# A change to a kernel

A Trainium2 kernel in raw Bass. Each change is traced through the code before it is run; then its result is given, and at the end why.

## The inputs

The reference program's inputs, by name, type and shape:

~~~text
x: float32 [8, 256, 128]
ctx_1024: float32 [8, 256, 128]
g_xattn: float32 [2]
g_ffn: float32 [2]
L0_xattn_Wq: float32 [128, 128]
L0_xattn_Wk: float32 [128, 128]
L0_xattn_Wv: float32 [128, 128]
L0_xattn_lambda_q1: float32 [4]
L0_xattn_lambda_q2: float32 [4]
L0_xattn_lambda_k1: float32 [4]
L0_xattn_lambda_k2: float32 [4]
L0_ffn_gate_w: float32 [128, 8]
L0_ffn_gate_b: float32 [8]
L0_ffn_w1: float32 [8, 128, 512]
L0_ffn_b1: float32 [8, 512]
L0_ffn_w2: float32 [8, 512, 128]
L0_ffn_b2: float32 [8, 128]
L1_xattn_ln_l_w: float32 [128]
L1_xattn_ln_l_b: float32 [128]
L1_xattn_ln_c_w: float32 [128]
L1_xattn_ln_c_b: float32 [128]
L1_xattn_Wq: float32 [128, 1024]
L1_xattn_Wkv: float32 [128, 2048]
L1_xattn_Wo: float32 [1024, 128]
L1_xattn_bo: float32 [128]
L1_ffn_W_lin: float32 [128, 128]
L1_ffn_b_lin: float32 [128]
L1_ffn_gate_w: float32 [8, 128]
L1_ffn_left: float32 [8, 128, 4]
L1_ffn_right: float32 [8, 4, 128]
~~~

## The kernel

This version passes the check below. Parts that the changes do not touch are left out, as marked.

~~~python
from contextlib import ExitStack
from math import exp
import concourse.bass as bass
from concourse import mybir
F32 = mybir.dt.float32
BF16 = mybir.dt.bfloat16
F16 = mybir.dt.float16
F32R = mybir.dt.float32r
ALU = mybir.AluOpType
ACT = mybir.ActivationFunctionType
AX = mybir.AxisListType
P = 128
BATCH, SEQ, DIM = 8, 256, 128
TILES = BATCH * SEQ // P
TPB = SEQ // P
BANK = 512
TPK = BANK // P
CHUNKS = TILES // TPK
EPS = 1e-5
SUBW, HEADS_A, HEADW_A = 4, 16, 8
ROWT, GROUPS = 4, 8
Q_PARTS = (0, 0, 0, 1, 1, 2)
K_PARTS = (0, 1, 2, 0, 1, 0)
PAIRS = len(Q_PARTS)
KROWS = PAIRS * SUBW
MROWS = 2
SLOTS = 3
VPARTS = 3
VCOLS = VPARTS * HEADW_A + 1
LAMBDA_INIT = 0.8
SCALE_A = SUBW ** -0.5
PRING = 8
LAG = 5
A_TILES = ROWT * GROUPS
B_TILES = 2 * GROUPS
QUARTER = 4
HALF = GROUPS // 2
LOADS = 2 * ROWT + 1
COMBINE_LINKS = 7
COMBINE_AT = 8
EXPERTS, CAP, FF = 8, 80, 512
FCH = FF // P
EROWS = EXPERTS * CAP
ECH = EROWS // P
EHALF = EROWS // 2
def lo_on_vector(b, k):
    if isinstance(b, int) and b == BATCH - 1:
        return k % 2 == 1
    return k % 4 == 3
LO_V = sum(lo_on_vector(0, t) for t in range(B_TILES))
LO_G = B_TILES - LO_V
WIDE, HEADS_B, HEADW_B = 1024, 16, 64
PAIRS_B = HEADS_B // 2
SCALE_B = HEADW_B ** -0.5
CLIP = 11.0
RING_B = 4
LAG_B = 2
HEADC_B = HEADW_B + 1
VMID_B, VLOW_B = HEADC_B, HEADC_B + HEADW_B
VCOLS_B = VLOW_B + HEADW_B
AHEAD_B = 2
JOBS_V = 4
V_AT = 2
RING_QK = 4
JOBS_FIRST = [("qk", 0)] + [("v", j) for j in range(JOBS_V)] + [("qk", 1)]
def jobs_with(m, last):
    jobs = [] if last and m + AHEAD_B >= PAIRS_B else [("qk", (m + AHEAD_B) % PAIRS_B, (m + AHEAD_B) // PAIRS_B)]
    if not last and 0 <= m - V_AT < JOBS_V:
        jobs.append(("v", m - V_AT, 1))
    return jobs
JOBS_B = sum(len(jobs_with(m, False)) for m in range(PAIRS_B))
assert JOBS_B % 2 == 0 and len(JOBS_FIRST) % 2 == 0
def job_count(b, m, last=False):
    return b * JOBS_B + (len(JOBS_FIRST) + sum(len(jobs_with(i, last)) for i in range(m)))
def jobs_for_pair(b, m, last=False):
    if m >= AHEAD_B:
        return job_count(b, m - AHEAD_B, last) + 1
    if isinstance(b, int) and b == 0:
        return JOBS_FIRST.index(("qk", m)) + 1
    return job_count(b - 1, PAIRS_B - AHEAD_B + m) + 1
RANK = 4
ER = EXPERTS * RANK
class Chain:
    def __init__(self, eng, sem):
        self.eng, self.sem, self.n, self.base = eng, sem, 0, 0
    def mark(self, ins):
        ins.then_inc(self.sem, 1)
        self.n += 1
    def follow(self):
        self.eng.wait_ge(self.sem, self.base + self.n)
    def link(self, ins):
        self.mark(ins)
        self.follow()
def batches(eng, step, chain=None, links=0):
    step(0, 0, 0, True, False)
    turns = (BATCH - 2) // SLOTS
    with eng.Fori(0, turns) as i:
        if chain:
            start, chain.base = chain.n, i * (SLOTS * links)
        for j in range(1, SLOTS + 1):
            step(i * SLOTS + j, j % SLOTS, i + j // SLOTS, False, False)
    if chain:
        assert chain.n - start == SLOTS * links
        chain.n, chain.base = start + turns * SLOTS * links, 0
    step(BATCH - 1, (BATCH - 1) % SLOTS, (BATCH - 1) // SLOTS, False, True)
def batch_pairs(eng, step, chain=None, links=0):
    step(0, 0, True, False)
    turns = (BATCH - 2) // 2
    with eng.Fori(0, turns) as i:
        if chain:
            start, chain.base = chain.n, i * (2 * links)
        for j in (1, 2):
            step(i * 2 + j, j % 2, False, False)
    if chain:
        assert chain.n - start == 2 * links
        chain.n, chain.base = start + turns * 2 * links, 0
    step(BATCH - 1, (BATCH - 1) % 2, False, True)
def build(nc, I, out):
    with ExitStack() as ctx:
        def sb(name, shape, dt=F32, scope=ctx):
            return scope.enter_context(nc.sbuf_tensor(name, shape, dt))
        def sem(name):
            return ctx.enter_context(nc.semaphore(name))
        ps = ctx.enter_context(nc.psum_tensor("ps", [P, 8, BANK], F32))
        BANK_A, BANK_B, BANK_O, BANK_M = (0, 1), (2, 4), 6, 7
        ROW_BANKS = (2, 3, 6, 7)
# ... lines 127 to 138 left out
        rstd = sb("rstd", [P, TILES])
        table_in = sb("table_in", [P, 1])
        cT = sb("cT", [P, TILES, P])
        w3 = sb("w3", [P, 3, DIM])
# ... lines 143 to 169 left out
        before = sb("before", [P, P], BF16)
        onesb = sb("onesb", [P, P], BF16)
        onesh = sb("onesh", [P, P], F16)
        attn0, ffn0 = ExitStack(), ExitStack()
        vp = sb("vp", [P, TILES, HEADS_A, VCOLS], BF16, attn0)
        qaug = [sb(f"qaug{i}", [P, GROUPS, SEQ], BF16, attn0) for i in range(SLOTS)]
        kaug = [sb(f"kaug{i}", [P, GROUPS, ROWT, SEQ], BF16, attn0) for i in range(SLOTS)]
        vbuf = [sb(f"vbuf{i}", [P, TPB, HEADS_A, VCOLS], BF16, attn0) for i in range(SLOTS)]
        nmax = [sb(f"nmax{i}", [P, TPB, ROWT, HALF], F32, attn0) for i in range(2)]
        mpart = [sb(f"mpart{i}", [P, TPB, ROWT, MROWS, HALF], BF16, attn0) for i in range(2)]
        mT = [sb(f"mT{i}", [ROWT * MROWS * HALF, SEQ], BF16, attn0) for i in range(2)]
        ov = sb("ov", [P, TPB * ROWT * 4, 2, HEADW_A], F32, attn0)
        rs = sb("rs", [P, TPB * ROWT * 4, 2], F32, attn0)
        early, loop_a = ExitStack(), ExitStack()
        xn = sb("xn", [P, TILES, DIM], F32, early)
        xT = sb("xT", [P, TILES, P], F32, early)
        qk32 = sb("qk32", [P, 2, TILES * P], F32, early)
        parts = sb("parts", [P, 2, 3, TILES * P], BF16, early)
        res = sb("res", [P, 2, BANK], F32, early)
        mfill = sb("mfill", [ROWT * MROWS * GROUPS, 2, BANK], BF16, early)
        v32 = sb("v32", [P, TILES, DIM], F32, early)
        vres = xn
        early.close()
        pexp = [sb(f"pexp{i}", [P, 2, TPB, SEQ], F32, loop_a) for i in range(PRING)]
        plo = [sb(f"plo{i}", [P, 2, TPB, SEQ], F16, loop_a) for i in range(PRING)]
        oraw = [sb(f"oraw{i}", [P, TPB * ROWT, 4, 2 * VCOLS], F32, loop_a) for i in range(SLOTS)]
        loop_a.close()
        attn0.close()
        w1 = sb("w1", [P, EXPERTS, FF], F32, ffn0)
        w2 = sb("w2", [P, EXPERTS * FCH, DIM], F32, ffn0)
        xn1 = sb("xn1", [P, TILES, DIM], F32, ffn0)
        xT1 = sb("xT1", [P, TILES, P], F32, ffn0)
        lg = sb("lg", [P, TILES, EXPERTS], F32, ffn0)
        ne = sb("ne", [P, TILES, EXPERTS], F32, ffn0)
        t16 = sb("t16", [P, TILES], F32, ffn0)
        gprob = sb("gprob", [P, TILES], F32, ffn0)
        mask = sb("mask", [P, EXPERTS, TILES], BF16, ffn0)
        upto = sb("upto", [P, EXPERTS, TILES], F32, ffn0)
        prior = sb("prior", [P, EXPERTS, TILES], BF16, ffn0)
        over = sb("over", [P, EXPERTS, TILES], F32, ffn0)
        place = sb("place", [P, TILES], F32, ffn0)
        onehot = [sb(f"onehot{i}", [P, EROWS], F32R, ffn0) for i in range(4)]
        diag = sb("diag", [P, TILES, P], F16, ffn0)
        place_row = sb("place_row", [P, TILES * P], F16, ffn0)
        onehotT = sb("onehotT", [P, ECH, TILES * P], BF16, ffn0)
        tokT = sb("tokT", [P, EROWS], F32, ffn0)
        xn1_high = sb("xn1_high", [P, TILES, DIM], F32R, ffn0)
        dispatch = ExitStack()
        xn1_low = sb("xn1_low", [P, TILES, DIM], F32R, dispatch)
        dispatch.close()
        hidden = sb("hidden", [P, EXPERTS * FCH, CAP], F32, ffn0)
        yT = sb("yT", [P, EROWS], F32, ffn0)
        yrow = sb("yrow", [P, ECH, P], F32, ffn0)
        ypart = sb("ypart", [P, 3, ECH, P], BF16, ffn0)
        yres = sb("yres", [P, ECH, P], F32, ffn0)
        ffn0.close()
        attn1 = ExitStack()
        xn2 = sb("xn2", [P, TILES, DIM], F32, attn1)
        latT = sb("latT", [P, TILES, P], F32, attn1)
        tok_b = [sb(f"tok_b{i}", [P, 2, SEQ], F32, attn1) for i in range(2)]
        tok_parts = [[sb(f"tok_parts{i}_{p}", [P, 2, SEQ], F32R, attn1) for p in range(2)] for i in range(2)]
        q_parts = [[sb(f"q_parts{i}_{p}", [P, 2, SEQ], F32R, attn1) for p in range(2)] for i in range(RING_QK)]
        k_parts = [[sb(f"k_parts{i}_{p}", [P, SEQ], F32R, attn1) for p in range(2)] for i in range(RING_QK)]
        v1 = [sb(f"v1_{i}", [P, TPB, HEADS_B, VCOLS_B], BF16, attn1) for i in range(2)]
        v1res = [sb(f"v1res{i}", [P, BANK], F32, attn1) for i in range(2)]
        pclip = [sb(f"pclip{i}", [P, TPB, 2, SEQ], F32, attn1) for i in range(RING_B)]
        pclo = [sb(f"pclo{i}", [P, TPB, 2, SEQ], F16, attn1) for i in range(RING_B)]
        rsum = [sb(f"rsum{i}", [P, TPB * 2], F32, attn1) for i in range(2)]
        on = [sb(f"on{i}", [P, TPB, 2, HEADW_B], F32, attn1) for i in range(2)]
        oT = [sb(f"oT{i}", [P, PAIRS_B, SEQ], F32, attn1) for i in range(2)]
        ysum = sb("ysum", [P, TPB, DIM], F32, attn1)
        wq_parts = [sb(f"wq_parts{p}", [P, WIDE], F32R, attn1) for p in range(2)]
        wkv_parts = [sb(f"wkv_parts{p}", [P, 2 * WIDE], F32R, attn1) for p in range(2)]
        attn1.close()
        ffn1 = ExitStack()
        xn3 = sb("xn3", [P, TILES, DIM], F32, ffn1)
        xT3 = sb("xT3", [P, TILES, P], F32, ffn1)
        lt = sb("lt", [P, TILES, EXPERTS + ER], F32, ffn1)
        sc = sb("sc", [P, TILES, EXPERTS], F32, ffn1)
        rest = sb("rest", [P, TILES, EXPERTS], F32, ffn1)
        cand = sb("cand", [P, TILES, EXPERTS], F32, ffn1)
        best = sb("best", [P, 2, TILES, EXPERTS], F32, ffn1)
        u16 = sb("u16", [P, TILES], F32, ffn1)
        tw = sb("tw", [P, TILES, ER], F32, ffn1)
        twT = sb("twT", [P, CHUNKS * P], F32, ffn1)
        base = sb("base", [P, TILES, DIM], F32, ffn1)
        ffn1.close()
        qk_dram = nc.dram_tensor("qk_dram", [2, ROWT, (KROWS + MROWS) * GROUPS, TILES * P], BF16).ap()
        ld_x, ld_c, ld_w, ld_small = sem("ld_x"), sem("ld_c"), sem("ld_w"), sem("ld_small")
        out_stored = sem("out_stored")
        dve_self, act_self, pool_self = sem("dve_self"), sem("act_self"), sem("pool_self")
        consts_ready = sem("consts_ready")
        var_ready, std_ready, xn_ready = sem("var_ready"), sem("std_ready"), sem("xn_ready")
        job_full, job_out = sem("job_full"), sem("job_out")
        qk_split = sem("qk_split")
        qk_first, qk_rest = sem("qk_first"), sem("qk_rest")
        fill_ready, slot_clear = sem("fill_ready"), sem("slot_clear")
        v_cast, v_split = sem("v_cast"), sem("v_split")
        lam_sum, lam_exp, coef_ready = sem("lam_sum"), sem("lam_exp"), sem("coef_ready")
        aug_loaded = [sem(f"aug_loaded{i}") for i in range(SLOTS)]
        m_loaded = [[sem(f"m_loaded{i}_{h}") for h in range(2)] for i in range(SLOTS)]
        a_full, a_used = sem("a_full"), sem("a_used")
        b_full, exp_done = sem("b_full"), sem("exp_done")
        lo_pool, lo_dve = sem("lo_pool"), sem("lo_dve")
        pv_done, o_saved = sem("pv_done"), sem("o_saved")
        m_split, m_turned, m_copied = sem("m_split"), sem("m_turned"), sem("m_copied")
        ld_ffn, ld_experts = sem("ld_ffn"), sem("ld_experts")
        ctx_var, ctx_std, cx_normed = sem("ctx_var"), sem("ctx_std"), sem("cx_normed")
        x1_ready, xn1_split = sem("x1_ready"), sem("xn1_split")
        ffn_consts = sem("ffn_consts")
        bT_full, bT_out = sem("bT_full"), sem("bT_out")
        xT_full, xT_out = sem("xT_full"), sem("xT_out")
        logits_full, logits_max, logits_exp = sem("logits_full"), sem("logits_max"), sem("logits_exp")
        mask_ready, rank_full = sem("mask_ready"), sem("rank_full")
        place_ready, diag_ready = sem("place_ready"), sem("diag_ready")
        onehot_ready, onehot_used = sem("onehot_ready"), sem("onehot_used")
        row_full, row_out, onehotT_ready = sem("row_full"), sem("row_out"), sem("onehotT_ready")
        tok_full, tok_out = sem("tok_full"), sem("tok_out")
        h_full, h_biased, h_ready = sem("h_full"), sem("h_biased"), sem("h_ready")
        y_full, y_biased, yrow_full, yrow_out, y_split = sem("y_full"), sem("y_biased"), sem("yrow_full"), sem("yrow_out"), sem("y_split")
        moe_full, moe_used = sem("moe_full"), sem("moe_used")
        ld_l1 = sem("ld_l1")
        ones1_ready = sem("ones1_ready")
        ctxT_full, ctxT_out = sem("ctxT_full"), sem("ctxT_out")
        batch_loaded = [sem(f"batch_loaded{i}") for i in range(2)]
        weights_split, tok_high, tok_split = sem("weights_split"), sem("tok_high"), sem("tok_split")
        proj_full, proj_high, proj_used = sem("proj_full"), sem("proj_high"), sem("proj_used")
        v1_mid, v1_split = sem("v1_mid"), sem("v1_split")
        s_full, s_exp, s_clip, s_low = sem("s_full"), sem("s_exp"), sem("s_clip"), sem("s_low")
        o_full, o_norm, oT_full, oT_out = sem("o_full"), sem("o_norm"), sem("oT_full"), sem("oT_out")
        out_full, out_used = sem("out_full"), sem("out_used")
        ld_f1, right_clear = sem("ld_f1"), sem("right_clear")
        w1T_full, w1T_out = sem("w1T_full"), sem("w1T_out")
        lt_full, lt_out = sem("lt_full"), sem("lt_out")
        sc_shifted, sc_exp, tw_ready = sem("sc_shifted"), sem("sc_exp"), sem("tw_ready")
        twT_full, twT_out = sem("twT_full"), sem("twT_out")
        base_full, base_out, base_added = sem("base_full"), sem("base_out"), sem("base_added")
        lin_full, lin_used = sem("lin_full"), sem("lin_used")
        block = ctx.enter_context(nc.Block())
        JOBS = [("w", 0)] + [(what, c) for c in range(CHUNKS) for what in ("cT", "xT", "q", "k", "v")]
        job_at = {job: n for n, job in enumerate(JOBS)}
        def hi_of(k):
            return pexp[k % PRING][:].bitcast(BF16).rearrange("p r n (t two) -> p r n t two", two=2)[:, :, :, :, 1]
        def clip_hi_of(m):
            return pclip[m % RING_B][:].bitcast(BF16).rearrange("p n r (t two) -> p n r t two", two=2)[:, :, :, :, 1]
        def proj_bank(n):
            return ps[:, (5, 7)[n % 2], :]
        def qk_pieces(n, pair):
            bank, slot = proj_bank(n), pair % RING_QK
            rows = [slice(HEADW_B * r, HEADW_B * (r + 1)) for r in range(2)]
            return [([q[rows[r], r, :] for q in q_parts[slot]], bank[rows[r], 0:SEQ]) for r in range(2)] + \
                   [([k[:] for k in k_parts[slot]], bank[:, SEQ:2 * SEQ])]
        def v_piece(par, j, at):
            t, half = divmod(j, 2)
            return v1[par][:, t, 8 * half:8 * half + 8, at:at + HEADW_B]
        def first_tokens(src):
            return src[:, 0:TPB, :].rearrange("p t n -> p (t n)")
        def by_head(bank):
            return bank.rearrange("p (h d) -> p h d", d=HEADW_B)
        def head_bank(k):
            return BANK_B[k % 2]
        @block.sync
        def _(sp):
            tok = lambda ap: ap.rearrange("b (t p) d -> p (b t) d", p=P)
            for c in range(CHUNKS):
                sp.dma_start(x[:, TPK * c:TPK * c + TPK, :], tok(I["x"])[:, TPK * c:TPK * c + TPK, :]).then_inc(ld_x, 16)
            for k, n in enumerate(("Wq", "Wk", "Wv")):
                sp.dma_start(w3[:, k, :], I["L0_xattn_" + n]).then_inc(ld_w, 16)
            sp.dma_start(cx[:], tok(I["ctx_1024"])).then_inc(ld_c, 16)
            for k, n in enumerate(("lambda_q1", "lambda_k1", "lambda_q2", "lambda_k2")):
                sp.dma_start(lam_in[:, k, :], I["L0_xattn_" + n].partition_broadcast(P)).then_inc(ld_small, 16)
            for k, n in enumerate(("g_xattn", "g_ffn")):
                sp.dma_start(gates[:, 2 * k:2 * k + 2], I[n].partition_broadcast(P)).then_inc(ld_small, 16)
            sp.dma_start(gate_w[:], I["L0_ffn_gate_w"]).then_inc(ld_ffn, 16)
            sp.dma_start(gate_b[:], I["L0_ffn_gate_b"].partition_broadcast(P)).then_inc(ld_ffn, 16)
            sp.dma_start(b1_in[:], I["L0_ffn_b1"].rearrange("e (c f) -> (e c) f", f=P)).then_inc(ld_ffn, 16)
            sp.dma_start(b2_in[:], I["L0_ffn_b2"]).then_inc(ld_ffn, 16)
            sp.dma_start(wq1[:], I["L1_xattn_Wq"]).then_inc(ld_l1, 16)
            sp.dma_start(wkv1[:], I["L1_xattn_Wkv"]).then_inc(ld_l1, 16)
            sp.dma_start(wo1[:], I["L1_xattn_Wo"].rearrange("(m p) d -> p m d", p=P)).then_inc(ld_l1, 16)
            for k, n in enumerate(("ln_l_w", "ln_l_b", "ln_c_w", "ln_c_b")):
                sp.dma_start(lnf[:, k:k + 1], I["L1_xattn_" + n].rearrange("(d o) -> d o", o=1)).then_inc(ld_l1, 16)
            sp.dma_start(bo1[:], I["L1_xattn_bo"].partition_broadcast(P)).then_inc(ld_l1, 16)
            sp.dma_start(wl_in[:], I["L1_ffn_W_lin"]).then_inc(ld_f1, 16)
            sp.dma_start(gw_in[:], I["L1_ffn_gate_w"]).then_inc(ld_f1, 16)
            sp.dma_start(gl[:, EXPERTS:].rearrange("p (e r) -> p e r", r=RANK),
                         I["L1_ffn_left"].rearrange("e d r -> d e r")).then_inc(ld_f1, 16)
            sp.wait_ge(right_clear, 1)
            for t in range(TPK):
                sp.dma_start(right[ER * t:ER * (t + 1), t, :], I["L1_ffn_right"].rearrange("e r o -> (e r) o")).then_inc(ld_f1, 16)
            sp.dma_start(blin[:], I["L1_ffn_b_lin"].partition_broadcast(P)).then_inc(ld_f1, 16)
            sp.wait_ge(fill_ready, 1)
            def store_fill(c, stored):
                for side in range(2):
                    sp.dma_start(qk_dram[side, :, KROWS * GROUPS:, BANK * c:BANK * c + BANK], mfill[:, side, :]).then_inc(stored, 16)
            store_fill(0, qk_first)
            def store_parts(cols, done, stored):
                for side, which in enumerate((Q_PARTS, K_PARTS)):
                    sp.wait_ge(qk_split, 2 * done - 1 + side)
                    for pair, part in enumerate(which):
                        rows = slice(pair * SUBW * GROUPS, (pair + 1) * SUBW * GROUPS)
                        sp.dma_start(qk_dram[side, :, rows, cols], parts[:, side, part, cols]).then_inc(stored, 16)
            store_parts(slice(0, BANK), 1, qk_first)
            sp.wait_ge(qk_first, 16 * 2 * (PAIRS + 1))
            sp.wait_ge(v_split, 1)
            def load_batch(b, s):
                for r in range(ROWT):
                    row = P // ROWT * r
                    for side, dst in enumerate((qaug[s][row:row + KROWS + MROWS, :, :],
                                                kaug[s][row:row + KROWS + MROWS, :, r, :])):
                        sp.dma_start(dst, qk_dram[side, r, :, bass.ds(b * SEQ, SEQ)].rearrange(
                            "(c g) t -> c g t", g=GROUPS)).then_inc(aug_loaded[s], 16)
                sp.dma_start(vbuf[s][:], vp[:, bass.ds(b * TPB, TPB), :, :]).then_inc(aug_loaded[s], 16)
            def m_rows(b, s, half):
                sp.wait_ge(m_copied, b * 2 + half + 1)
                for r in range(ROWT):
                    row = P // ROWT * r + KROWS
                    sp.dma_start(qaug[s][row:row + MROWS, HALF * half:HALF * half + HALF, :],
                                 mT[half][r * MROWS * HALF:(r + 1) * MROWS * HALF, :]).then_inc(m_loaded[s][half], 16)
            assert 2 * SEQ == BANK
            for b in range(2):
                sp.wait_ge(slot_clear, b + 1)
                load_batch(b, b)
            for c in range(1, CHUNKS):
                store_fill(c, qk_rest)
            store_parts(slice(BANK, TILES * P), CHUNKS, qk_rest)
            m_rows(0, 0, 0)
            m_rows(0, 0, 1)
            sp.wait_ge(qk_rest, 16 * 2 * (PAIRS + CHUNKS - 1))
            sp.wait_ge(v_split, CHUNKS)
            sp.wait_ge(slot_clear, SLOTS)
            load_batch(2, 2)
# ... lines 402 to 413 left out
            def load_tokens(b, par):
                for side, src in enumerate((latT, cT)):
                    sp.dma_start(tok_b[par][:, side, :].rearrange("p (t n) -> p t n", n=P),
                                 src[:, bass.ds(b * TPB, TPB), :]).then_inc(batch_loaded[par], 16)
# ... lines 418 to 429 left out
        def _(pool):
            c = Chain(pool, pool_self)
            nc.gpsimd.memset(table_in[:], 1.0)
            c.link(nc.gpsimd.memset(ident[:], 0.0))
            c.link(nc.gpsimd.affine_select(out=ident[:], in_=ident[:], compare_op=ALU.not_equal, fill=1.0, base=0,
# ... lines 435 to 444 left out
            for n in range(CHUNKS):
# ... lines 446 to 451 left out
                c.link(nc.gpsimd.tensor_copy(vpart[1], heads(vres)))
                nc.gpsimd.tensor_tensor(vpart[2], heads(vres), vpart[1], ALU.subtract).then_inc(v_split, 1)
            nc.gpsimd.iota(iota_e[:], [[0, TILES], [1, EXPERTS]], base=0, channel_multiplier=0, allow_small_or_imprecise_dtypes=True)
            nc.gpsimd.iota(place0[:], [[CAP, EXPERTS], [0, TILES]], base=0, channel_multiplier=0, allow_small_or_imprecise_dtypes=True)
# ... lines 456 to 463 left out
            def step(b, s, turn, first, last):
                for k in range(B_TILES):
                    if not lo_on_vector(b, k):
                        pool.wait_ge(exp_done, b * B_TILES + k + 1)
                        nc.gpsimd.tensor_tensor(plo[k % PRING][:], pexp[k % PRING][:], hi_of(k), ALU.subtract).then_inc(lo_pool, 1)
# ... lines 469 to 488 left out
            def split_v(b, par, j):
                pool.wait_ge(v1_mid, b * JOBS_V + (j + 1))
                nc.gpsimd.tensor_tensor(v_piece(par, j, VLOW_B), by_head(v1res[j % 2][:]), v_piece(par, j, VMID_B),
                                        ALU.subtract).then_inc(v1_split, 1)
            for j in range(JOBS_V):
                split_v(0, 0, j)
            def step(b, par, first, last):
                for m in range(PAIRS_B):
                    pool.wait_ge(s_clip, b * PAIRS_B + (m + 1))
                    nc.gpsimd.tensor_tensor(pclo[m % RING_B][:], pclip[m % RING_B][:], clip_hi_of(m), ALU.subtract).then_inc(s_low, 1)
                    for what, j, ahead in jobs_with(m, last):
                        if what == "v":
                            split_v(b + ahead, 1 - par, j)
# ... lines 502 to 511 left out
        def _(pe):
# ... lines 513 to 540 left out
            def score_a(b, s, a):
                g, r = a // ROWT, a % ROWT
                if not (isinstance(b, int) and b * A_TILES + a < 2):
                    pe.wait_ge(a_used, b * A_TILES + (a - 1))
                for t in range(TPB):
                    mm = nc.tensor.matmul(ps[:, BANK_A[a % 2], SEQ * t:SEQ * t + SEQ],
                                          qaug[s][:, g, P * t:P * t + P], kaug[s][:, g, r, :],
                                          start=True, stop=True)
                mm.then_inc(a_full, 1)
            def turn_max(b, half):
                pe.wait_ge(m_split, b * 2 + half + 1)
                if not (isinstance(b, int) and b * 2 + half < 1):
                    pe.wait_ge(m_copied, b * 2 + half)
                for t in range(TPB):
                    mm = nc.tensor.transpose(
                        ps[0:ROWT * MROWS * HALF, BANK_M, 0:SEQ // 2].bitcast(BF16)[:, P * t:P * t + P],
                        mpart[half][:, t, :, :, :], identb[:])
                mm.then_inc(m_turned, 1)
# ... lines 559 to 596 left out
            def turn_x(src, n):
                for i in range(CHUNKS):
                    pe.wait_ge(xn_ready, CHUNKS * n + i + 1)
                    for t in range(TPK):
                        mm = nc.tensor.transpose(ps[:, i, P * t:P * t + P], src[:, TPK * i + t, :], ident[:])
                    mm.then_inc(xT_full, 1)
# ... lines 603 to 653 left out
            for n in range(CHUNKS):
                nc.tensor.matmul(ps[:, ROW_BANKS[n], :], onesh[:], diag[:, TPK * n:TPK * n + TPK, :], start=True, stop=True).then_inc(row_full, 1)
            pe.wait_ge(tok_out, 1)
            pe.wait_ge(ld_experts, 16 * 2)
            for e in range(EXPERTS):
# ... lines 659 to 717 left out
            def scores(b, m, last):
                pe.wait_ge(proj_used, jobs_for_pair(b, m, last))
                if not (isinstance(b, int) and b * PAIRS_B + m < 2):
                    pe.wait_ge(s_exp, b * PAIRS_B + (m - 1))
                slot = m % RING_QK
                for t in range(TPB):
                    for i, (a, c) in enumerate(((0, 0), (0, 1), (1, 0))):
                        mm = nc.tensor.matmul(ps[:, 2 * (m % 2) + t, :], k_parts[slot][a][:, P * t:P * t + P],
                                              q_parts[slot][c][:], start=i == 0, stop=i == 2)
                mm.then_inc(s_full, 1)
# ... lines 728 to 737 left out
                        for nt in range(TPB):
                            high, low = clip_hi_of(m)[:, nt, r, P * t:P * t + P], pclo[m % RING_B][:, nt, r, P * t:P * t + P]
                            nc.tensor.matmul(whole, high, v[:, nt, 0:HEADC_B], start=nt == 0, stop=False)
                            nc.tensor.matmul(width, high, v[:, nt, VMID_B:VLOW_B], start=False, stop=False)
                            nc.tensor.matmul(width, high, v[:, nt, VLOW_B:VCOLS_B], start=False, stop=False)
                            nc.tensor.matmul(width, low, v[:, nt, VMID_B:VLOW_B], start=False, stop=False)
                            mm = nc.tensor.matmul(whole, low, v[:, nt, 0:HEADC_B], start=False, stop=nt == TPB - 1)
                mm.then_inc(o_full, 1)
            def turn_o(b, par, m):
                pe.wait_ge(o_norm, b * PAIRS_B + (m + 1))
                if not (isinstance(b, int) and b * PAIRS_B + m < 1):
                    pe.wait_ge(oT_out, b * PAIRS_B + m)
                if m == 0 and not (isinstance(b, int) and b == 0):
                    pe.wait_ge(out_used, b)
                for t in range(TPB):
                    mm = nc.tensor.transpose(ps[:, 6, P * t:P * t + P],
                                             on[m % 2][:, t, :, :].rearrange("p r d -> p (r d)"), ident[:])
                mm.then_inc(oT_full, 1)
            def output(b, par):
                pe.wait_ge(oT_out, (b + 1) * PAIRS_B)
                for t in range(TPB):
                    for m in range(PAIRS_B):
                        mm = nc.tensor.matmul(ps[:, 6, P * t:P * t + P], oT[par][:, m, P * t:P * t + P], wo1[:, m, :],
                                              start=m == 0, stop=m == PAIRS_B - 1)
                mm.then_inc(out_full, 1)
            pe.wait_ge(weights_split, 1)
            pe.wait_ge(tok_split, 1)
            for n, (what, j) in enumerate(JOBS_FIRST):
                project(n, n, what, j, 0, 0)
            def earlier(do, b, par, m, lag, first):
                if m >= lag:
                    do(b, par, m - lag)
                elif not first:
                    do(b - 1, 1 - par, PAIRS_B - lag + m)
            def step(b, par, first, last):
                n = 0
                for m in range(PAIRS_B):
                    scores(b, m, last)
                    for what, j, ahead in jobs_with(m, last):
                        if what == "v" and j == 0:
                            pe.wait_ge(tok_split, b + 2)
                        project(job_count(b, 0, last) + n, n, what, j, b + ahead, par if ahead == 0 else 1 - par)
                        n += 1
                        if what == "qk":
                            if m == LAG_B + 1 and not first:
                                output(b - 1, 1 - par)
                            earlier(apply_v, b, par, m, LAG_B, first)
                    if not jobs_with(m, last):
                        earlier(apply_v, b, par, m, LAG_B, first)
                    earlier(turn_o, b, par, m, LAG_B + 1, first)
            batch_pairs(pe, step)
            last_b, par = BATCH - 1, (BATCH - 1) % 2
            for m in range(LAG_B + 1):
                if m < LAG_B:
                    apply_v(last_b, par, PAIRS_B - LAG_B + m)
                turn_o(last_b, par, PAIRS_B - LAG_B - 1 + m)
            output(last_b, par)
            pe.wait_ge(ld_f1, 16 * (4 + TPK))
            pe.wait_ge(out_used, BATCH)
            nc.tensor.transpose(ps[:, 4, 0:P], wl_in[:], ident[:])
            nc.tensor.transpose(ps[:, 4, P:P + EXPERTS], gw_in[:], ident[0:EXPERTS, 0:EXPERTS]).then_inc(w1T_full, 1)
            turn_x(xn3, 3)
            pe.wait_ge(w1T_out, 1)
            pe.wait_ge(xT_out, 3 * CHUNKS)
            for t in range(TILES):
                mm = nc.tensor.matmul(ps[:, 5 + t // 8, (EXPERTS + ER) * (t % 8):(EXPERTS + ER) * (t % 8 + 1)], xT3[:, t, :], gl[:],
                                      start=True, stop=True)
            mm.then_inc(lt_full, 1)
            for n in range(CHUNKS):
                for t in range(TPK):
                    bank = ps[:, n, P * t:P * t + P]
                    mm = nc.tensor.matmul(bank, xT3[:, TPK * n + t, :], wlT[:], start=True, stop=True)
                mm.then_inc(base_full, 1)
            pe.wait_ge(tw_ready, 1)
            for n in range(CHUNKS):
                mm = nc.tensor.transpose(ps[:, 4, P * n:P * n + P], tw[:, TPK * n:TPK * n + TPK, :].rearrange("p t n -> p (t n)"), ident[:])
            mm.then_inc(twT_full, 1)
            pe.wait_ge(base_out, CHUNKS)
            pe.wait_ge(twT_out, 1)
            for n in range(CHUNKS):
                nc.tensor.matmul(ps[:, n, :], twT[:, P * n:P * n + P], right[:], start=True, stop=True).then_inc(lin_full, 1)
        @block.scalar
        def _(act):
            c = Chain(act, act_self)
            def job(what, n):
                act.wait_ge(job_full, job_at[(what, n)] + 1)
                return ps[:, job_at[(what, n)] % 8, :]
            def root(n, twice=False):
                act.wait_ge(var_ready, n + 1)
                if twice:
                    root_of = nc.scalar.activation(std[:], mv[:, :, 1], ACT.Sqrt, bias=eps[:, 1:2], scale=1 + EPS)
                else:
                    root_of = nc.scalar.activation(std[:], mv[:, :, 1], ACT.Sqrt, bias=eps[:, 0:1])
                root_of.then_inc(std_ready, 1)
            def load_table(func):
                nc.scalar.activation(table_in[:], table_in[:], func)
            root(0)
            src = job("w", 0)
            for k in range(2):
                nc.scalar.activation(w3T[:, k, :].rearrange("p (r d g) -> p r g d", r=ROWT, g=GROUPS),
                                     src[:, P * k:P * k + P].rearrange("p (r g d) -> p r g d", r=ROWT, g=GROUPS), ACT.Copy)
            nc.scalar.activation(w3T[:, 2, :], src[:, 2 * P:3 * P], ACT.Copy).then_inc(job_out, 1)
            for what, n in JOBS[1:]:
                tiles, cols = slice(TPK * n, TPK * n + TPK), slice(BANK * n, BANK * n + BANK)
                dst = {"xT": xT[:, tiles, :], "cT": cT[:, tiles, :], "v": v32[:, tiles, :],
                       "q": qk32[:, 0, cols], "k": qk32[:, 1, cols]}[what]
                nc.scalar.activation(dst, job(what, n), ACT.Copy).then_inc(job_out, 1)
            act.wait_ge(lam_sum, 1)
            nc.scalar.activation(tg[:], gates[:], ACT.Tanh)
            nc.scalar.activation(lam_e[:], lam_s[:], ACT.Exp).then_inc(lam_exp, 1)
            def copy_max(b, half):
                act.wait_ge(m_turned, b * 2 + half + 1)
                nc.scalar.activation(mT[half][:], ps[0:ROWT * MROWS * HALF, BANK_M, 0:SEQ // 2].bitcast(BF16), ACT.Copy).then_inc(m_copied, 1)
            def save_o(b, s, q):
                act.wait_ge(pv_done, b * B_TILES + (q + 1) * QUARTER)
                nc.scalar.activation(oraw[s][:, :, q, :],
                                     ps[:, BANK_O, 0:TPB * ROWT * 2 * VCOLS].rearrange("p (a c) -> p a c", c=2 * VCOLS),
                                     ACT.Copy).then_inc(o_saved, 1)
            def step(b, s, turn, first, last):
                for k in range(B_TILES):
                    act.wait_ge(b_full, b * B_TILES + (k + 1))
                    if not (isinstance(b, int) and b * B_TILES + k < PRING):
                        act.wait_ge(pv_done, b * B_TILES + (k + 1 - PRING))
                    bank = head_bank(k)
                    nc.scalar.activation(pexp[k % PRING][:], ps[:, bank:bank + 2, :].rearrange("p r (n t) -> p r n t", n=TPB),
                                         ACT.Exp, scale=SCALE_A).then_inc(exp_done, 1)
                    if k == 1 and not first:
                        copy_max(b, 1)
                    if k == B_TILES // 2 + 2 and not last:
                        copy_max(b + 1, 0)
                    if k % QUARTER == 0:
                        q = k // QUARTER - 2
                        if q >= 0:
                            save_o(b, s, q)
                        elif not first:
                            save_o(b - 1, (s - 1) % SLOTS, q + 4)
            act.wait_ge(qk_first, 16 * 2 * (PAIRS + 1))
            act.wait_ge(qk_rest, 16 * 2 * (PAIRS + CHUNKS - 1))
            act.wait_ge(v_split, CHUNKS)
            copy_max(0, 0)
            copy_max(0, 1)
            batches(act, step)
            save_o(BATCH - 1, (BATCH - 1) % SLOTS, 2)
            save_o(BATCH - 1, (BATCH - 1) % SLOTS, 3)
            load_table(ACT.Sqrt)
            act.wait_ge(bT_full, 1)
            nc.scalar.activation(b1T[:], ps[:, 4, 0:EXPERTS * FCH], ACT.Copy)
            nc.scalar.activation(b2T[:], ps[:, 4, EXPERTS * FCH:EXPERTS * FCH + EXPERTS], ACT.Copy).then_inc(bT_out, 1)
            root(1)
            for n in range(CHUNKS):
                act.wait_ge(xT_full, n + 1)
                nc.scalar.activation(xT1[:, TPK * n:TPK * n + TPK, :], ps[:, n, :], ACT.Copy).then_inc(xT_out, 1)
            act.wait_ge(ctx_var, 1)
            nc.scalar.activation(std_c[:], mv_c[:, :, 1], ACT.Sqrt, bias=eps[:, 0:1]).then_inc(ctx_std, 1)
            load_table(ACT.Exp)
            act.wait_ge(logits_max, 1)
            nc.scalar.activation(lg[:], lg[:], ACT.Exp).then_inc(logits_exp, 1)
            act.wait_ge(onehot_used, TILES)
            for half in range(2):
                last = nc.scalar.activation(tokT[:, EHALF * half:EHALF * half + EHALF], ps[:, 4 + half, 0:EHALF], ACT.Copy)
            last.then_inc(tok_out, 1)
            for n in range(CHUNKS):
                act.wait_ge(row_full, n + 1)
                nc.scalar.activation(place_row[:, BANK * n:BANK * n + BANK], ps[:, ROW_BANKS[n], :], ACT.Copy).then_inc(row_out, 1)
            for e in range(EXPERTS):
                act.wait_ge(h_biased, e + 1)
                nc.scalar.activation(hidden[:, FCH * e:FCH * e + FCH, :], hidden[:, FCH * e:FCH * e + FCH, :],
                                     ACT.Gelu_apprx_tanh).then_inc(h_ready, 1)
            act.wait_ge(yrow_full, 1)
            nc.scalar.activation(yrow[:, 0:4, :], ps[:, 4, :], ACT.Copy)
            nc.scalar.activation(yrow[:, 4:ECH, :], ps[:, 5, 0:P], ACT.Copy).then_inc(yrow_out, 1)
            act.wait_ge(ld_l1, 16 * 8)
            for n in range(CHUNKS):
                act.wait_ge(ctxT_full, n + 1)
                nc.scalar.activation(cT[:, TPK * n:TPK * n + TPK, :], ps[:, 4 + n, :], ACT.Identity,
                                     bias=lnf[:, 3:4], scale=lnf[:, 2:3]).then_inc(ctxT_out, 1)
            load_table(ACT.Sqrt)
            act.wait_ge(ld_l1, 16 * 8)
            root(2, twice=True)
            for n in range(CHUNKS):
                act.wait_ge(xT_full, CHUNKS + n + 1)
                nc.scalar.activation(latT[:, TPK * n:TPK * n + TPK, :], ps[:, n, :], ACT.Identity,
                                     bias=lnf[:, 1:2], scale=lnf[:, 0:1]).then_inc(xT_out, 1)
            def split_tokens(b, par):
                if isinstance(b, int) and b == 0:
                    act.wait_ge(xT_out, CHUNKS + 1)
                    act.wait_ge(ctxT_out, 1)
                    for side, src in enumerate((latT, cT)):
                        last = nc.scalar.activation(tok_parts[par][0][:, side, :], first_tokens(src), ACT.Copy)
                    last.then_inc(tok_high, 1)
                    return
                act.wait_ge(batch_loaded[par], (b - par) * 16 + par * 32)
                nc.scalar.activation(tok_parts[par][0][:], tok_b[par][:], ACT.Copy).then_inc(tok_high, 1)
            def copy_proj(count, n, what, j, par):
                act.wait_ge(proj_full, count + 1)
                if what == "qk":
                    for dst, src in qk_pieces(n, j):
                        last = nc.scalar.activation(dst[0], src, ACT.Copy)
                else:
                    last = nc.scalar.activation(v_piece(par, j, 0), by_head(proj_bank(n)), ACT.Copy)
                last.then_inc(proj_high, 1)
            def copy_oT(b, par, m):
                act.wait_ge(oT_full, b * PAIRS_B + (m + 1))
                nc.scalar.activation(oT[par][:, m, :], ps[:, 6, 0:SEQ], ACT.Copy).then_inc(oT_out, 1)
            act.wait_ge(ones1_ready, 1)
            split_tokens(0, 0)
            for n, (what, j) in enumerate(JOBS_FIRST):
                copy_proj(n, n, what, j, 0)
            def step(b, par, first, last):
                n = 0
                for m in range(PAIRS_B):
                    act.wait_ge(s_full, b * PAIRS_B + (m + 1))
                    if not (isinstance(b, int) and b * PAIRS_B + m < RING_B):
                        act.wait_ge(o_full, b * PAIRS_B + (m + 1 - RING_B))
                    nc.scalar.activation(pclip[m % RING_B][:], ps[:, 2 * (m % 2):2 * (m % 2) + 2, :].rearrange("p n (r t) -> p n r t", r=2),
                                         ACT.Exp, scale=SCALE_B).then_inc(s_exp, 1)
                    if m == 1 and not last:
                        split_tokens(b + 1, 1 - par)
                    for what, j, ahead in jobs_with(m, last):
                        copy_proj(job_count(b, 0, last) + n, n, what, j, 1 - par)
                        n += 1
                    if m >= LAG_B + 1:
                        copy_oT(b, par, m - LAG_B - 1)
                    elif not first:
                        copy_oT(b - 1, 1 - par, PAIRS_B - LAG_B - 1 + m)
            batch_pairs(act, step)
            for m in range(PAIRS_B - LAG_B - 1, PAIRS_B):
                copy_oT(BATCH - 1, (BATCH - 1) % 2, m)
            load_table(ACT.Sqrt)
            act.wait_ge(w1T_full, 1)
            nc.scalar.activation(wlT[:], ps[:, 4, 0:P], ACT.Copy)
            nc.scalar.activation(gl[:, 0:EXPERTS], ps[:, 4, P:P + EXPERTS], ACT.Copy).then_inc(w1T_out, 1)
            root(3)
            for n in range(CHUNKS):
                act.wait_ge(xT_full, 2 * CHUNKS + n + 1)
                nc.scalar.activation(xT3[:, TPK * n:TPK * n + TPK, :], ps[:, n, :], ACT.Copy).then_inc(xT_out, 1)
            load_table(ACT.Exp)
            act.wait_ge(sc_shifted, 1)
            nc.scalar.activation(sc[:], sc[:], ACT.Exp).then_inc(sc_exp, 1)
            for n in range(CHUNKS):
                act.wait_ge(base_full, n + 1)
                nc.scalar.activation(base[:, TPK * n:TPK * n + TPK, :], ps[:, n, :], ACT.Copy, scale=tg[:, 3:4]).then_inc(base_out, 1)
            act.wait_ge(twT_full, 1)
            nc.scalar.activation(twT[:], ps[:, 4, :], ACT.Copy).then_inc(twT_out, 1)
        @block.vector
        def _(dve):
            c = Chain(dve, dve_self)
            nc.vector.memset(eps[:, 0:1], EPS)
            nc.vector.memset(eps[:, 1:2], EPS * EPS)
            def stats(src, tiles=range(TILES)):
                for t in tiles:
                    last = nc.vector.bn_stats(stat[:, t, :], src[:, t, :])
                return last
            def variances(last):
                c.link(last)
                for t in range(TILES):
                    last = nc.vector.bn_aggr(mv[:, t, :], stat[:, t, :])
                last.then_inc(var_ready, 1)
            def norm(n, src, dst):
                dve.wait_ge(std_ready, n + 1)
                c.link(nc.vector.reciprocal(rstd[:], std[:]))
                for t in range(TILES):
                    last = nc.vector.tensor_scalar(dst[:, t, :], src[:, t, :], mv[:, t, 0:1], rstd[:, t:t + 1], ALU.subtract, ALU.mult)
                    if t % TPK == TPK - 1:
                        last.then_inc(xn_ready, 1)
# ... lines 1003 to 1006 left out
            c.link(nc.vector.tensor_tensor(lam_pr[:], lam_in[:, 0:4:2, :], lam_in[:, 1:4:2, :], ALU.mult))
            nc.vector.tensor_reduce(lam_s[:], lam_pr[:], AX.X, ALU.add).then_inc(lam_sum, 1)
            for n in range(CHUNKS):
                cols = slice(BANK * n, BANK * n + BANK)
                for side, what in enumerate("qk"):
# ... lines 1012 to 1016 left out
                    nc.vector.tensor_tensor(parts[:, side, 2, cols], r, parts[:, side, 1, cols], ALU.subtract).then_inc(qk_split, 1)
            dve.wait_ge(lam_exp, 1)
            c.link(nc.vector.tensor_tensor(lam[:], lam_e[:, 0:1], lam_e[:, 1:2], ALU.subtract))
            c.link(nc.vector.tensor_scalar(lam[:], lam[:], LAMBDA_INIT, -1.0, ALU.add, ALU.mult))
            nc.vector.tensor_copy(coef[:, 0:1], tg[:, 0:1])
            c.link(nc.vector.tensor_tensor(coef[:, 1:2], lam[:], tg[:, 0:1], ALU.mult))
            def max_a(b, a):
                g, r = a // ROWT, a % ROWT
                dve.wait_ge(a_full, b * A_TILES + (a + 1))
                nc.vector.tensor_reduce(nmax[g // HALF][:, :, r, g % HALF],
                                        ps[:, BANK_A[a % 2], :].rearrange("p (t n) -> p t n", t=TPB),
                                        AX.X, ALU.max, negate=True).then_inc(a_used, 1)
            def split_max(b, half):
                dve.wait_ge(a_used, b * A_TILES + (half + 1) * (A_TILES // 2))
                whole = nmax[half][:].rearrange("p t r g -> p (t r) g")
                part = mpart[half][:].rearrange("p t r m g -> p (t r) m g")
                c.link(nc.vector.tensor_copy(part[:, :, 0, :], whole))
                nc.vector.tensor_tensor(part[:, :, 1, :], whole, part[:, :, 0, :], ALU.subtract).then_inc(m_split, 1)
            def combine(b, s, n):
# ... lines 1036 to 1040 left out
                if n == 0:
                    dve.wait_ge(o_saved, b * 4 + 4)
                c.follow()
                if n == 0:
                    c.mark(nc.vector.tensor_tensor(o, part[1], part[2], ALU.add))
                if n == 1:
                    c.mark(nc.vector.tensor_tensor(o, o, part[0], ALU.add))
                if n == 2:
                    c.mark(nc.vector.reciprocal(r, raw[:, :, VCOLS - 1]))
                if n == 3:
                    c.mark(nc.vector.tensor_tensor(rs[:], rs[:], coef[:].unsqueeze(1).broadcast_to([P, TPB * ROWT * 4, 2]), ALU.mult))
                if n == 4:
                    c.mark(nc.vector.tensor_tensor(o, o, r.unsqueeze(2).broadcast_to([P, TPB * ROWT * 8, HEADW_A]), ALU.mult))
                if n == 5:
                    c.mark(nc.vector.tensor_tensor(ov[:, :, 0, :], ov[:, :, 0, :], ov[:, :, 1, :], ALU.add))
                if n == 6:
                    c.mark(nc.vector.tensor_tensor(xb, xb, ov[:, :, 0, :], ALU.add))
            for a in range(A_TILES):
                max_a(0, a)
# ... lines 1060 to 1062 left out
            def step(b, s, turn, first, last):
                for k in range(B_TILES):
# ... lines 1065 to 1081 left out
                    if last and k == B_TILES - 1:
                        c.follow()
                        for t in range(TILES):
                            var = nc.vector.bn_aggr(mv_c[:, t, :], stat_c[:, t, :])
# ... lines 1086 to 1165 left out
            def split_tokens(b, par):
                dve.wait_ge(tok_high, b + 1)
                if isinstance(b, int) and b == 0:
                    for side, src in enumerate((latT, cT)):
                        last = nc.vector.tensor_tensor(tok_parts[par][1][:, side, :], first_tokens(src), tok_parts[par][0][:, side, :], ALU.subtract)
                    last.then_inc(tok_split, 1)
                    return
                nc.vector.tensor_tensor(tok_parts[par][1][:], tok_b[par][:], tok_parts[par][0][:], ALU.subtract).then_inc(tok_split, 1)
# ... lines 1174 to 1186 left out
            def norm_o(b, m):
                dve.wait_ge(o_full, b * PAIRS_B + (m + 1))
                src = ps[:, 4, 0:2 * TPB * HEADC_B].rearrange("p (a c) -> p a c", c=HEADC_B)
                c.link(nc.vector.reciprocal(rsum[m % 2][:], src[:, :, HEADW_B]))
                nc.vector.tensor_tensor(on[m % 2][:].rearrange("p t r d -> p (t r) d"), src[:, :, 0:HEADW_B],
                                        rsum[m % 2][:].unsqueeze(2).broadcast_to([P, 2 * TPB, HEADW_B]),
                                        ALU.mult).then_inc(o_norm, 1)
            def add_output(b):
                dve.wait_ge(out_full, b + 1)
                c.link(nc.vector.tensor_tensor(ysum[:], ps[:, 6, 0:SEQ].rearrange("p (t d) -> p t d", t=TPB),
                                               bo1[:].unsqueeze(1).broadcast_to([P, TPB, DIM]), ALU.add))
                xb = x[:, bass.ds(b * TPB, TPB), :]
                nc.vector.scalar_tensor_tensor(xb, ysum[:], tg[:, 1:2], xb, ALU.mult, ALU.add).then_inc(out_used, 1)
# ... lines 1200 to 1203 left out
            def tail(b, par, m, first):
                if m == LAG_B + 1 and not first:
                    add_output(b - 1)
                if m >= LAG_B:
                    norm_o(b, m - LAG_B)
                elif not first:
                    norm_o(b - 1, PAIRS_B - LAG_B + m)
# ... lines 1211 to 1231 left out
            norm(3, x, xn3)
            dve.wait_ge(lt_full, 1)
            for half in range(2):
                last = nc.vector.tensor_copy(lt[:, 8 * half:8 * half + 8, :],
# ... lines 1236 to 1265 left out
INPUTS = ['x', 'ctx_1024', 'g_xattn', 'g_ffn', 'L0_xattn_Wq', 'L0_xattn_Wk', 'L0_xattn_Wv', 'L0_xattn_lambda_q1',
# ... lines 1267 to 1270 left out
def kernel(**inputs):
# ... lines 1272 to 1276 left out
    for name in INPUTS:
        a = np.ascontiguousarray(inputs[name])
        arrays["in_" + name] = a
        args[name] = nc.dram_tensor("in_" + name, a.shape, mybir.dt.from_np(a.dtype), kind="ExternalInput").ap()
    out = nc.dram_tensor("out", (BATCH, SEQ, DIM), F32, kind="ExternalOutput").ap()
# ... lines 1282 to 1285 left out
~~~

## The check

Each version is built for the chip and then run in the instruction-level simulator with its race detector on. The run must end, and the outputs must be finite and agree with the reference within bounds. A version can fail by a data race, a semaphore race, a deadlock, NaN or inf, wrong values, a read of memory that it has not written, or a refusal by the build. The simulator fills memory that was never written with NaN and refuses most reads of bytes that still belong to an earlier tile.

## Change 1, to the kernel above

~~~diff
--- before.py
+++ after.py
@@ -264,8 +264,8 @@
         qk_split = sem("qk_split")
         qk_first, qk_rest = sem("qk_first"), sem("qk_rest")
         fill_ready, slot_clear = sem("fill_ready"), sem("slot_clear")
-        v_cast, v_split = sem("v_cast"), sem("v_split")
-        lam_sum, lam_exp, coef_ready = sem("lam_sum"), sem("lam_exp"), sem("coef_ready")
+        v_split = sem("v_split")
+        lam_sum, lam_exp = sem("lam_sum"), sem("lam_exp")
         aug_loaded = [sem(f"aug_loaded{i}") for i in range(SLOTS)]
         m_loaded = [[sem(f"m_loaded{i}_{h}") for h in range(2)] for i in range(SLOTS)]
         a_full, a_used = sem("a_full"), sem("a_used")
@@ -284,7 +284,7 @@
         place_ready, diag_ready = sem("place_ready"), sem("diag_ready")
         onehot_ready, onehot_used = sem("onehot_ready"), sem("onehot_used")
         row_full, row_out, onehotT_ready = sem("row_full"), sem("row_out"), sem("onehotT_ready")
-        tok_full, tok_out = sem("tok_full"), sem("tok_out")
+        tok_out = sem("tok_out")
         h_full, h_biased, h_ready = sem("h_full"), sem("h_biased"), sem("h_ready")
         y_full, y_biased, yrow_full, yrow_out, y_split = sem("y_full"), sem("y_biased"), sem("yrow_full"), sem("yrow_out"), sem("y_split")
         moe_full, moe_used = sem("moe_full"), sem("moe_used")
@@ -300,7 +300,7 @@
         out_full, out_used = sem("out_full"), sem("out_used")
         ld_f1, right_clear = sem("ld_f1"), sem("right_clear")
         w1T_full, w1T_out = sem("w1T_full"), sem("w1T_out")
-        lt_full, lt_out = sem("lt_full"), sem("lt_out")
+        lt_full = sem("lt_full")
         sc_shifted, sc_exp, tw_ready = sem("sc_shifted"), sem("sc_exp"), sem("tw_ready")
         twT_full, twT_out = sem("twT_full"), sem("twT_out")
         base_full, base_out, base_added = sem("base_full"), sem("base_out"), sem("base_added")
@@ -830,7 +830,9 @@
                     root_of = nc.scalar.activation(std[:], mv[:, :, 1], ACT.Sqrt, bias=eps[:, 0:1])
                 root_of.then_inc(std_ready, 1)
             def load_table(func):
-                nc.scalar.activation(table_in[:], table_in[:], func)
+                if c.n:
+                    c.follow()
+                c.mark(nc.scalar.activation(table_in[:], table_in[:], func))
             root(0)
             src = job("w", 0)
             for k in range(2):
@@ -892,6 +894,7 @@
             load_table(ACT.Exp)
             act.wait_ge(logits_max, 1)
             nc.scalar.activation(lg[:], lg[:], ACT.Exp).then_inc(logits_exp, 1)
+            load_table(ACT.Gelu_apprx_tanh)
             act.wait_ge(onehot_used, TILES)
             for half in range(2):
                 last = nc.scalar.activation(tokT[:, EHALF * half:EHALF * half + EHALF], ps[:, 4 + half, 0:EHALF], ACT.Copy)
~~~

### Trace

1. The diff, hunk by hunk.
- Hunk 1 drops the declarations of the semaphores `v_cast` and `coef_ready`; `v_split`, `lam_sum` and `lam_exp` stay.
- Hunk 2 drops `tok_full`; `tok_out` stays.
- Hunk 3 drops `lt_out`; `lt_full` stays.
- Hunk 4 changes `load_table` on ScalarE: it calls `c.follow()` when `c.n` is nonzero, then `c.mark(...)` on the activation. It touches `table_in` ([P, 1], F32), `act_self` and the counter `c.n`.
- Hunk 5 adds `load_table(ACT.Gelu_apprx_tanh)` between the `Exp` of `lg` and `act.wait_ge(onehot_used, TILES)`. It touches `table_in` and `act_self`.

2. Is any of the four removed names still used? In the printed lines:
- `v_cast`: the printed split of v signals with `.then_inc(v_split, 1)` and orders itself with `c.link(nc.gpsimd.tensor_copy(vpart[1], heads(vres)))`. The name does not appear.
- `coef_ready`: `coef` is written on VectorE, ending in `c.link(nc.vector.tensor_tensor(coef[:, 1:2], ...))`, and read on VectorE in `combine` at `n == 3`. The chain orders that pair, so no cross-engine semaphore is called for.
- `tok_full`: the copy into `tokT` waits on `act.wait_ge(onehot_used, TILES)`, and TensorE waits on `pe.wait_ge(tok_out, 1)`. Nothing printed waits on `tok_full`.
- `lt_out`: `dve.wait_ge(lt_full, 1)` precedes the copy into `lt`. After it TensorE writes banks 0 to 3 (`ps[:, n, ...]`) and bank 4, never banks 5 and 6 that hold the `lt` product, so no printed line needs a release.

Lines 446 to 451, 603 to 653 and 1236 to 1265 are left out, and a use there cannot be checked. The diff removes no `wait_ge` and no `then_inc`, so every order of the passing version remains. Fewer semaphores lowers the count against the 256 on the core, of which some are reserved.

3. The count on `act_self`. `c = Chain(act, act_self)` starts with `n = 0`, `base = 0`. The scalar block is printed whole and no other line in it uses `c`. `batches(act, step)` and `batch_pairs(act, step)` are called without a chain, so `base` stays 0. All calls of `load_table` lie outside the `Fori` loops, so each runs once:
- Call 1, `Sqrt`, after the last `save_o`: `c.n = 0`, no wait, `act_self` goes to 1.
- Call 2, `Exp`, after `ctx_std`: waits for 1, goes to 2.
- Call 3, `Gelu_apprx_tanh` (new): waits for 2, goes to 3.
- Call 4, `Sqrt`, before `root(2, twice=True)`: waits for 3, goes to 4.
- Call 5, `Sqrt`, after the last `copy_oT`: waits for 4, goes to 5.
- Call 6, `Exp`, after the copies into `xT3`: waits for 5, goes to 6.

Can different increments meet one wait? At each wait for k exactly k increments have been issued, and increment k+1 is issued only after that wait. Each wait therefore names one instruction. The increment sits on the activation itself, which the Trainium skill ("PSUM — Partial Sum Buffer") states is the form that fires on completion.

4. Can the new waits hang? Each waits on an earlier instruction of the same engine, and that activation depends on nothing but the previous link. The wait for 2 at call 3 refers to call 2, which was issued before `act.wait_ge(logits_max, 1)`. No other engine enters the cycle, and none waits on `act_self`, so every wait is met.

5. Who writes `table_in` before its first read? `nc.gpsimd.memset(table_in[:], 1.0)` is the first GpSimd instruction and carries no increment. It is followed by `c.link(nc.gpsimd.memset(ident[:], 0.0))`, and later by `.then_inc(v_split, 1)`. ScalarE passes `act.wait_ge(v_split, CHUNKS)` before `batches(act, step)`, hence before call 1. The Trainium skill ("TensorE: Matmul & The Clock Gate") gives GpSimd as strict FIFO per Q7 core, and an instruction completes only when all eight cores are done; each core has then finished its share of the memset. Call 1 keeps its place and its reads; the diff only adds an increment to it. `table_in` is allocated in `ctx`, not in a closed scope, so no other tensor shares its bytes.

6. The hazard of the new call. Call 2 writes `table_in`, and call 3 reads and writes it with only the `Exp` of `lg` between them. On ScalarE a read after a write needs a wait or an explicit drain, and the earlier unchained form would have left this pair without one. Hunk 4 supplies it: `c.follow()` emits `wait_ge(act_self, 2)`, met by call 2's `then_inc`. Call 4 is ordered after call 3 by the wait for 3 in the same way. GpSimd does not touch `table_in` again in the printed lines.

7. Does the value stay finite? The new function could give a negative number that the next `Sqrt` turns into NaN. The values run:
- Call 1: sqrt(1.0) = 1.0.
- Call 2: exp(1.0) = 2.718.
- Call 3: gelu(2.718) is about 2.71, positive, since the gate of a positive input is near 1.
- Call 4: sqrt(2.71) = 1.646.
- Call 5: sqrt(1.646) = 1.283.
- Call 6: exp(1.283) = 3.61.

Every input is positive and small. No output is computed from `table_in` in the printed code, so the results are unaffected by its value.

8. Is the new instruction legal, and does it disturb its neighbours? Its operands are one SBUF F32 tensor of 128 partitions by 1 element, in place, on ScalarE, which reads and writes SBUF. `ACT.Gelu_apprx_tanh` is the function of the later activation on `hidden`, so the NEFF gains no further table set. Before it stands the `Exp` of `lg`, which has its own `then_inc(logits_exp, 1)` and shares no bytes with `table_in`. After it come `ACT.Copy` activations into `tokT` and `place_row`, now run with the gelu set active. The Trainium skill ("ScalarE: Activation LUTs") states that copy is filler in every set and that the back end places a load before any activation that needs one. The new call touches no PSUM bank, so the reads of banks 4, 5 and `ROW_BANKS` keep their waits on `onehot_used` and `row_full`. The effect on those reads is a short delay ahead of those waits.

9. Weighing. No printed line shows a fault: the semaphore counts run 1 to 6 with one producer each, the values stay finite, and no wait or increment is removed. The riskiest new access is call 3's read of `table_in` shortly after call 2's write, and `c.follow()` in `load_table` closes it with the wait for 2. The remaining exposure is a use of `v_cast`, `coef_ready`, `tok_full` or `lt_out` in lines that are left out, which would stop the build, but the printed dependencies are carried by other semaphores. The version is expected to pass.

Verdict before the run: it passes the check (chance of passing: 93 in 100).

### Result

The version passed the check.

## Why change 1 passed

A near version failed with a data race:

~~~text
RaceCondition: Single-core race (core 0)
READ(table_in) without proper synchronization with prior op WRITE(table_in) which is Activation instruction #212, but this READ is only synchronized with Activation instructions through #210.
Prior Instruction I-7253 : ACT Activation out=[dt.float32@table_in_set:[[1, 128], [1, 1]]] in=[dt.float32@table_in_set:[[1, 128], [1, 1]], 0, 1, 0] func=ActivationFunctionType.Exp 
Current Instruction I-7256 : ACT Activation out=[dt.float32@table_in_set:[[1, 128], [1, 1]]] in=[dt.float32@table_in_set:[[1, 128], [1, 1]], 0, 1, 0] func=ActivationFunctionType.Gelu_apprx_tanh 
~~~

From that version to this one:

~~~diff
--- before.py
+++ after.py
@@ -265,6 +265,6 @@
         qk_first, qk_rest = sem("qk_first"), sem("qk_rest")
         fill_ready, slot_clear = sem("fill_ready"), sem("slot_clear")
-        v_cast, v_split = sem("v_cast"), sem("v_split")
-        lam_sum, lam_exp, coef_ready = sem("lam_sum"), sem("lam_exp"), sem("coef_ready")
+        v_split = sem("v_split")
+        lam_sum, lam_exp = sem("lam_sum"), sem("lam_exp")
         aug_loaded = [sem(f"aug_loaded{i}") for i in range(SLOTS)]
         m_loaded = [[sem(f"m_loaded{i}_{h}") for h in range(2)] for i in range(SLOTS)]
@@ -285,5 +285,5 @@
         onehot_ready, onehot_used = sem("onehot_ready"), sem("onehot_used")
         row_full, row_out, onehotT_ready = sem("row_full"), sem("row_out"), sem("onehotT_ready")
-        tok_full, tok_out = sem("tok_full"), sem("tok_out")
+        tok_out = sem("tok_out")
         h_full, h_biased, h_ready = sem("h_full"), sem("h_biased"), sem("h_ready")
         y_full, y_biased, yrow_full, yrow_out, y_split = sem("y_full"), sem("y_biased"), sem("yrow_full"), sem("yrow_out"), sem("y_split")
@@ -301,5 +301,5 @@
         ld_f1, right_clear = sem("ld_f1"), sem("right_clear")
         w1T_full, w1T_out = sem("w1T_full"), sem("w1T_out")
-        lt_full, lt_out = sem("lt_full"), sem("lt_out")
+        lt_full = sem("lt_full")
         sc_shifted, sc_exp, tw_ready = sem("sc_shifted"), sem("sc_exp"), sem("tw_ready")
         twT_full, twT_out = sem("twT_full"), sem("twT_out")
@@ -831,5 +831,7 @@
                 root_of.then_inc(std_ready, 1)
             def load_table(func):
-                nc.scalar.activation(table_in[:], table_in[:], func)
+                if c.n:
+                    c.follow()
+                c.mark(nc.scalar.activation(table_in[:], table_in[:], func))
             root(0)
             src = job("w", 0)
~~~

The exposed place is the new `load_table(ACT.Gelu_apprx_tanh)`. It reads `table_in`, which `load_table(ACT.Exp)` wrote two ScalarE instructions earlier. The rule comes from the message: a read needs synchronization, such as a semaphore wait, that covers the prior write, even on the same engine.

The near version had the new call with the bare activation. The message names the pair: I-7253 (`Exp`, Activation instruction #212) writes and I-7256 (`Gelu_apprx_tanh`) reads, synchronized only through #210. The one wait between them is `act.wait_ge(logits_max, 1)`. It is raised in lines that are left out, by an engine that had likely followed ScalarE only as far as the last copy into `xT1`, two activations before #212.

In this version `c.mark(...)` increments `act_self` when the `Exp` completes, bringing it to 2. `c.follow()` makes the gelu call wait for 2.

The bare line also stood in the earlier passing kernel. There each call came after a wait on another engine that had itself waited on later ScalarE work: `h_biased`, for example, likely follows `pe.wait_ge(tok_out, 1)`.

Stale same-engine reads have been measured on VectorE, where one intervening instruction removes them. The message is stricter, since the `Exp` of `lg` intervenes here. No printed output depends on `table_in`. The chip was not run.

The trace in hindsight. The forecast was right. Step 6 decided it: it named the `Exp` write and the gelu read of `table_in`, the pair in the message, and closed them with the wait for 2. The counts 1 to 6 in step 3 and the values in step 7 recount correctly. Step 2 rested on left-out lines for uses of `v_cast`, `coef_ready`, `tok_full` and `lt_out`; the build succeeded, so no executed use remains. Step 5's order from the GpSimd memset through `v_split` also leaned on a partly left-out loop; the race detector accepted it.

To carry over. When an in-place instruction on a reused scratch tensor is added to an engine's stream, find the last write of that tensor on the same engine. Check that some wait or an explicit drain before the new read covers that write; the wait can be on a self-semaphore or a round trip through another engine that began after it.
